# Layer-normed multi-head attention followed by a top-two routed expert layer

A Trainium2 kernel in raw Bass, and a series of changes to it. Each change is traced through the code, then its result is given.

`plan` builds one ordered list of steps, `o.steps`, and records for each step that has an increment the semaphore and the count that mark its completion; every engine function walks that list, runs its own steps and waits on `at(...)` for the others. The first phase normalizes tokens into fp16 high and low halves, runs attention and the output projection, and routes each token to two of eight experts. The expert phase has NSLOT = 71 slots of 128 tokens: `gather` fetches rows into `xg`, `mxt` transposes them into `xT`, `mgu` multiplies by the first weights, `msig` to `mal` gate and split the result into `ah`, `mat` transposes it into `aTm`, and `mdn`, `myo` and `scatter` add the output. Buffers are slots in `arena` taken by slot index modulo their depth. PSUM banks are handed out by `take` and `leave`, which record the steps a new user of a bank must wait for.

## The inputs

The reference program's inputs, by name, type and shape:

~~~text
L0_attn_x: float32 [4, 1024, 512]
L0_attn_Wq: float32 [512, 512]
L0_attn_bq: float32 [512]
L0_attn_Wk: float32 [512, 512]
L0_attn_bk: float32 [512]
L0_attn_Wv: float32 [512, 512]
L0_attn_bv: float32 [512]
L0_attn_Wo: float32 [512, 512]
L0_attn_bo: float32 [512]
L0_ffn_gate_w: float32 [8, 512]
L0_ffn_w1: float32 [8, 704, 512]
L0_ffn_w2: float32 [8, 512, 352]
~~~

## The kernel

This version passes the check below. Parts that the changes do not touch are left out, as marked.

~~~python
import math
from contextlib import ExitStack
import numpy as np
import concourse.bass as bass
from concourse import mybir
P = 128
B, S, E = 4, 1024, 512
NT = B * S // P
H, D = 16, 32
NG = 4
NX, I = 8, 352
NSLOT = (2 * B * S) // P + NX - 1
IC = [128, 128, 96]
F32 = mybir.dt.float32
F16 = mybir.dt.float16
I32 = mybir.dt.int32
U32 = mybir.dt.uint32
ALU = mybir.AluOpType
ACT = mybir.ActivationFunctionType
AX = mybir.AxisListType.X
RMAX = bass.bass_isa.ReduceOp.max
XS = 1024.0
QDOWN = 2.0 ** -6
MASK = -1e30
W1N, W2N = 4 * 2 * I, 3 * E
WEND = NX * (W1N + W2N)
LAG = 4
J_ORDER = [0, 7, 1, 6, 2, 5, 3, 4]
AHEAD = 7
XDEEP = 3
ARENA = 50240
SLOPES = [2.0 ** (-0.5 * (h + 1)) for h in range(H)]
PASS = [(0, 0), (0, 1), (1, 0)]
PAIRS = [slice(0, 3, 2), slice(0, 4, 3), slice(1, 3)]
NU = 128 * B
WCHUNK = [(x, c) for x in range(NX) for c in range(4)] + [(x, 4 + c) for x in range(NX) for c in range(3)]
C_ID, C_U, C_ONE, C_REL, C_IOTA, C_SLOPE, C_ALPHA, C_TAU, C_END = 0, 128, 256, 384, 1408, 1416, 1432, 1436, 1436 + NSLOT
LW, LB, LG, MW, MB_, MG = range(6)
BND, SW, IW, SQ, IQ, SG, IG, CV, SQQ, CK, T0, CO, NQ = range(6, 19)
M1, M2, L1, L2, S1, I1, S2, I2, BA, SA, IA, NG1, GA, IY = range(20, 34)
LWC = 34
LWO, MWO, SWO, IWO = range(40, 44)
def unit(u):
    p, small = u // 8 % 4, u % 2
    return u // 128, u // 32 % 4, p if small else 7 - p, u // 2 % 4, (u // 8) % 2, (u // 32) % 2
def turn_parts(u):
    j = unit(u)[2]
    p = min(j, 7 - j)
    if u % 2:
        return [(0, p + 1, 0, 2)]
    if p == 0:
        return [(0, 4, 1, 1), (4, 8, 5, 1)]
    return [(0, p + 1, 1, 2)] + [(c, min(j + 1, c + 4), p + 1 + c, 1) for c in range(p + 1, j + 1, 4)]
def pv_work(j):
    return ([(kt, 0, 2 * kt, 2 * P) for kt in range(j + 1)]
            + [(kt, P, j + 1 + kt, P) for kt in range(j + 1, 8 - j)])
def half_place(b, half, i):
    return i % 3 if b else half * 4 + i
def half_before(b, half, i):
    if b == 0:
        return None
    if i == 3:
        return b, half, 0
    if half:
        return b, 0, 3 if i == 0 else i
    if b == 1:
        return 0, 0, i
    return b - 1, 1, 3 if i == 0 else i
def out_slot(b, i):
    return i % (6 if b == B - 1 else 2)
def slot_before(b, i):
    n = 6 if b == B - 1 else 2
    if i >= n:
        return b, i - n
    if b == 0 or i >= 2:
        return None
    return b - 1, 6 + i
class Order:
    def __init__(self):
        self.steps, self.total, self.count = [], {}, {}
        self.size = {"S": 2, "T": 2, "O": 1, "M": 2, "Y": 2}
        self.turn = dict.fromkeys(self.size, 0)
        self.bank, self.emptied, self.tenant = {}, {}, {}
    def add(self, kind, *key, sem=None, inc=1):
        self.steps.append((kind, *key))
        if inc:
            name = sem or kind
            self.total[name] = self.total.get(name, 0) + inc
            self.count[(kind, *key)] = name, self.total[name]
    def take(self, name, *key):
        i = self.turn[name] % self.size[name]
        self.turn[name] += 1
        self.bank[key] = i
        self.emptied[key] = self.tenant.get((name, i), [])
    def leave(self, name, key, *steps):
        self.tenant[(name, self.bank[key])] = list(steps)
def plan():
# ... lines 98 to 101 left out
    def lock():
        while held[0]:
            yield
        held[0] = True
    def flush():
        while later:
            later.pop(0)()
    def take_m(*key):
        if len(later) > 1:
            flush()
        o.take("M", *key)
    def lighter(n):
        m = max(load.values())
        for e in load:
            load[e] = max(load[e], m - 2.0)
        en = "act" if load["act"] <= load["dve"] else "dve"
        load[en] += 0.19 + n / (1200 if en == "act" else 960)
        return en[0]
    def ln_load(b, half):
        for i in range(4):
            add("xload", b, half, i, sem=f"x{i}{int(not b and half)}", inc=16)
    def ln_stats(b, half):
        for i in range(4):
            add("bn", b, half, i)
            load["dve"] += 0.7
            yield
        add("rsq", b, half)
        add("newton", b, half)
    def ln_tile(b, half, i):
        add("xn", b, half, i)
        add("xnh", b, half, i)
        add("xnl", b, half, i)
        load["dve"] += 0.4
        load["act"] += 0.7
    def ln_turn(b, half, i):
        add("xnd", b, half, i, sem=f"xnd{half_place(b, half, i)}", inc=16)
        key = "xtp", b, half, i
        take_m(*key)
        add(*key)
        def rest():
            en = lighter(512) if b else "a"
            add("xt", b, half, i, en, sem="xt" + en)
            o.count["xt", b, half, i] = o.count["xt", b, half, i, en]
            o.leave("M", key, ("xt", b, half, i))
        later.append(rest)
    def ln_gate(b):
        yield from lock()
        take_m("gate", b)
        for part in range(4):
            if part:
                yield
            add("gate", b, part, inc=part == 3)
        held[0] = False
        def rest():
            add("lg", b)
            o.leave("M", ("gate", b), ("lg", b))
        later.append(rest)
# ... lines 159 to 167 left out
        def rest():
            add("qk32", b, g, qk, half)
            o.leave("M", key, ("qk32", b, g, qk, half))
            load["act"] += 0.7
            load["dve"] += 0.4
# ... lines 173 to 177 left out
    def stack(b, g):
        for h in range(4):
            add("stack", b, g, h, sem=f"stack{(b * NG + g) % 2}{h}", inc=48)
# ... lines 181 to 189 left out
        def rest():
            load["dve"] += 0.7
            add("vsb", b, g, half)
            o.leave("M", key, ("vsb", b, g, half))
        later.append(rest)
    tpv = {}
    def score(u):
        o.take("S", "score", u)
        add("score", u)
        add("mx", u)
        o.leave("S", ("score", u), ("mx", u))
        load["dve"] += 0.14 + P * (unit(u)[2] + 1) / 960
    def exps(u):
        add("exp", u)
        load["act"] += 0.28 + P * (unit(u)[2] + 1) / 1200
    def turned(u):
        for i, (c0, c1, at, gap) in enumerate(turn_parts(u)):
            o.take("T", "tr", u, i)
            add("tr", u, i)
            en = lighter((c1 - c0) * P)
            add("pt", u, i, en, sem="pt" + en)
            o.count["pt", u, i] = o.count["pt", u, i, en]
            o.leave("T", ("tr", u, i), ("pt", u, i))
        if u % 8 == 7:
            add("rx", u)
            load["dve"] += 0.5
    def values(u):
        n = len(pv_work(unit(u)[2]))
        o.take("O", "pv", u)
        for i in range(n):
            add("pv", u, i, inc=i == n - 1)
            if i < 6 and i + 1 < n:
                yield
        o.count["pv", u] = o.count["pv", u, n - 1]
        add("rt", u)
        tpv[u] = True
    def scaled(u):
        tpv.pop(u)
        b, g, j = unit(u)[:3]
        add("rsb", u)
        add("a32", u)
        o.leave("O", ("pv", u), ("a32", u))
        load["act"] += 0.4
        load["dve"] += 0.4
        add("aT", u)
        ready[(b, g, j)] = ready[(b, g, 7 - j)] = now[0] + 2
    ready, now = {}, [0]
    def o_load(b, i):
        add("oload", b, i, sem=f"res{out_slot(b, i)}", inc=16)
        add("xbo", b, i)
# ... lines 240 to 248 left out
        def rest():
            load["dve"] += 0.7
            add("y", b, i)
            o.leave("M", key, ("y", b, i))
        later.append(rest)
    def o_store(b, i):
        add("ostore", b, i, sem=f"yd{out_slot(b, i)}", inc=16)
    n_raw = [0]
    raw_before = [None, None]
    def w_load(what, i):
        k = n_raw[0] % 2
        n_raw[0] += 1
        add("wload", what, i, sem=f"raw{k}", inc=16)
        o.bank["wload", what, i] = k
        o.emptied["wload", what, i] = raw_before[k]
        raw_before[k] = ("wmax" if what == "max" else "wsl", i)
    def w_max():
        w_load("max", 0)
        w_load("max", 1)
        for i in range(len(WCHUNK)):
            for _ in range(2):
                yield
            add("wmax", i)
            load["dve"] += 0.7
            if i + 2 < len(WCHUNK):
                w_load("max", i + 2)
# ... lines 275 to 289 left out
    def w_scales():
        add("wtop")
        add("wgmax")
        yield
        for part in range(5):
            add("wscale", part, inc=part == 4)
            if part < 4:
                yield
        yield
# ... lines 299 to 334 left out
    def win(lo):
        add("win", lo, inc=0)
        yield
# ... lines 338 to 357 left out
    def ln_all(b):
        yield from ln_steps(b)
        yield from ln_gate(b)
        yield
# ... lines 362 to 470 left out
    now[0] += 2
    while any(next(job[4], jobs) is None for job in jobs):
        flush()
    flush()
    s1, m1 = o.tenant["S", 1], o.tenant["M", 1]
    o.tenant["S", 1] = s1 + m1
    o.tenant["Y", 0], o.tenant["Y", 1] = o.tenant["O", 0], o.tenant["M", 0]
    o.turn["T"] = o.turn["S"] = 0
    def gather(s):
        add("gather", s, sem=f"xg{s % XDEEP}", inc=16)
    def turn_x(s):
        add("mxt", s, sem=f"mxt{s % XDEEP}", inc=16)
    def up(s):
        o.take("S", "mgu", s)
        add("mgu", s)
    def gated(s):
        add("msig", s)
        add("mglu", s)
        o.leave("S", ("mgu", s), ("mglu", s))
        add("mah", s)
        add("mal", s)
    def turn_a(s):
        add("mat", s, sem=f"mat{s % (AHEAD + 1)}", inc=16)
    def down(s):
        o.take("Y", "mdn", s)
        add("mdn", s)
        add("myo", s)
        o.leave("Y", ("mdn", s), ("myo", s))
        add("scatter", s, inc=16)
    add("experts", inc=0)
    for s in range(XDEEP - 1):
        gather(s)
        turn_x(s)
    for s in range(NSLOT + AHEAD):
        if s + XDEEP - 1 < NSLOT:
            gather(s + XDEEP - 1)
            turn_x(s + XDEEP - 1)
        if s < NSLOT:
            up(s)
        if 1 <= s <= NSLOT:
            turn_a(s - 1)
        if s < NSLOT:
            gated(s)
        if s >= AHEAD:
            down(s - AHEAD)
    return o
class Once:
    def __init__(self, engine):
        self.engine, self.made = engine, {}
    def wait_ge(self, sem, value):
        if self.made.get(sem.name, 0) < value:
            self.made[sem.name] = value
            self.engine.wait_ge(sem, value)
def program(nc, T):
    ctx = ExitStack()
    with ctx:
        build(nc, ctx, T)
def build(nc, ctx, T):
    o = plan()
    def sb(name, shape, dt):
        return ctx.enter_context(nc.sbuf_tensor(name, shape, dt))
    def ps(name, shape, dt):
        return ctx.enter_context(nc.psum_tensor(name, shape, dt))
    def dram(name, shape, dt):
        return nc.dram_tensor(name, shape, dt, kind="Internal").ap()
    plain = ["csth", "bias", "w0", "w1", "w2", "w3", "w4", "cst", "bb", "tokid", "z0", "z", "zmax", "pad",
             "dstep", "pstep", "win1_0", "win1_1", "win1_2", "win2_0", "win2_1", "win2_2"]
    sems = {n: ctx.enter_context(nc.semaphore("s_" + n)) for n in [*plain, *o.total]}
    def at(*step):
        name, value = o.count[step]
        return sems[name], value
    xn_d = dram("xn_d", [(NT + 1) * P, 2 * E], F16)
    list_d = dram("list_d", [NSLOT * P, 2], I32)
    w1_d = dram("w1_d", [P, 2, NX * W1N], F16)
    w2_d = dram("w2_d", [P, 2, NX * W2N], F16)
    arena = ctx.enter_context(nc.sbuf_tensor("arena", [P, ARENA], F32))
    names = "abcd"
    def place(at_, shape, dt):
        n = 1
        for d in shape[1:]:
            n *= d
        words = n // 2 if dt == F16 else n
        v = arena[:, at_:at_ + words]
        if dt != F32:
            v = v.bitcast(dt)
        if len(shape) > 2:
            k = names[:len(shape) - 1]
            v = v.rearrange(f"p ({' '.join(k)}) -> p {' '.join(k)}", **dict(zip(k, shape[1:])))
        return v, at_ + words
# ... lines 560 to 593 left out
    EARLY = to
# ... lines 595 to 605 left out
    assert to > WEND
    aT, to = place(to, [P, 2, 4, S], F16)
    LATE = to
    wo, to = place(to, [P, 2, 4, E], F16)
    bob, to = place(to, [P, E], F32)
    xb, to = place(to, [P, 4, E], F32)
    res, to = place(to, [P, 2, E], F32)
    assert to <= ARENA, to
    to = WEND
    xg, to = place(to, [P, XDEEP, 2 * E], F16)
    xT, to = place(to, [P, XDEEP, 8, P], F16)
    ex, to = place(to, [P, 2, I], F32)
    ac, to = place(to, [P, 2, I], F32)
    ah, to = place(to, [P, 3, 2, 3 * P], F16)
    aTm, to = place(to, [P, AHEAD + 1, 6, P], F16)
    yo, to = place(to, [P, 2, E], F32)
    assert to <= LATE, to
    GU = [ps(f"S{i}", [P, 1024], F32) for i in range(2)]
    SBK = [GU[0], GU[1][:, 0:512]]
    TB = [ps(f"T{i}", [P, 512], F32) for i in range(2)]
    OB = ps("O", [P, 512], F32)
    MBK = [ps("M", [P, 512], F32), GU[1][:, 512:1024]]
    YB = [OB, MBK[0]]
    rawA = PT.rearrange("p a h k c -> p (a h k c)")[:, 0:8192]
    rawW = rawA[:, 0:6144].rearrange("p (c n) -> p c n", c=4)
    rawO = rawA[:, 6144:8192].rearrange("p (c n) -> p c n", c=4)
    weights = arena[:, 0:WEND].bitcast(F16)
    XH = [xh[:, k, :] for k in range(3)] + [st[:, k, :] for k in range(4)]
    XH.append(hl[:, 0, :, :].rearrange("p a n -> p (a n)")[:, 0:2 * E])
    def col(i, n=1):
        return sc[:, i:i + n]
    def x_place(b, half, i):
        return xb[:, i, :] if b or not half else ring[i // 2 * 2][:, i % 2 * E:(i % 2 + 1) * E]
    def out_place(s):
        return res[:, s, :] if s < 2 else xb[:, s - 2, :]
    def w_rows(i):
        x, c = WCHUNK[i]
        return (2 * I, P) if c < 4 else (E, IC[c - 4])
    N = NT * NX
    tmp = xb[:, :, :].rearrange("p a n -> p (a n)")
    def t3(i):
        return tmp[:, i * N:(i + 1) * N].rearrange("p (t e) -> p t e", t=NT)
    pr = t3(0)
    LOW = [0, EARLY1, EARLY, WEND]
    def pieces(lo, hi):
        out = []
        for i in range(2):
            for x in range(NX):
                for d, n, base in ((w1_d, W1N, 0), (w2_d, W2N, 2 * NX * W1N)):
                    f = base + (i * NX + x) * n
                    if lo <= f // 2 + n // 2 - 1 < hi:
                        out.append((f, n, d, i, x))
        return sorted(out, key=lambda p: p[0])
# ... lines 659 to 663 left out
    LASTV = [("pv", NU - 1), ("pv", NU - 9)]
    def sync(sp):
        on = Once(sp)
        sp.dma_start(idh[:, :], T["cH"]).then_inc(sems["csth"], 16)
        for step in o.steps:
            kind, *key = step
            if kind == "xload":
                b, half, i = key
                t = b * 8 + half * 4 + i
                if b:
                    on.wait_ge(*at("xnl", *((b, 0) if half else (b - 1, 1) if b > 1 else (0, 0)), i))
                sp.dma_start(x_place(b, half, i), T["x"][t * P:(t + 1) * P, :]).then_inc(at(*step)[0], 16)
                if (b, half, i) == (0, 1, 3):
                    sp.dma_start(bcol[:, :], T["bcol"]).then_inc(sems["bias"], 16)
                    sp.dma_start(gwf[:, :, :], T["gw"]).then_inc(sems["bias"], 16)
                    for c in range(4):
                        sp.dma_start(rawW[:, c, :], T["wqkvT"][:, c, :]).then_inc(sems[f"w{c}"], 16)
                    sp.dma_start(rawO, T["woT"]).then_inc(sems["w4"], 16)
                    sp.dma_start(cF[:, :], T["cF"]).then_inc(sems["cst"], 16)
                    on.wait_ge(sems["z0"], 1)
                    zero = rexp[:, :, :].rearrange("p a n -> p (a n)").bitcast(F16)[:, 0:256]
                    for c in range(4):
                        sp.dma_start(xn_d[NT * P:, c * 256:(c + 1) * 256], zero).then_inc(sems["z"], 16)
                        sp.dma_start(T["out"][NT * P:, c * P:(c + 1) * P], rexp[:, 0, 0:P]).then_inc(sems["z"], 16)
            elif kind == "xnd" and key[0]:
# ... lines 689 to 703 left out
            elif kind == "oload":
# ... lines 705 to 708 left out
                if s > 1:
                    on.wait_ge(*at("listr"))
                    on.wait_ge(*at("route", 16))
                sp.dma_start(out_place(s), T["x"][t * P:(t + 1) * P, :]).then_inc(at(*step)[0], 16)
            elif kind == "ostore":
                b, i = key
                t = b * 8 + J_ORDER[i]
                on.wait_ge(*at("y", b, i))
                sp.dma_start(T["out"][t * P:(t + 1) * P, :], out_place(out_slot(b, i))).then_inc(at(*step)[0], 16)
            elif kind == "wload":
                x, c = WCHUNK[key[1]]
                n, rows = w_rows(key[1])
                if o.emptied[step]:
                    on.wait_ge(*at(*o.emptied[step]))
                src = T["w1T"][x][:, c, :] if c < 4 else T["w2T"][x, (c - 4) * P:(c - 4) * P + rows, :]
                sp.dma_start(raw[0:rows, o.bank[step], 0:n], src).then_inc(at(*step)[0], 16)
            elif kind == "wstore":
                x, c = WCHUNK[key[0]]
                n = w_rows(key[0])[0]
                on.wait_ge(*at("wsl", *key))
                f = x * W1N + c * 2 * I if c < 4 else x * W2N + (c - 4) * E
                sp.dma_start((w1_d if c < 4 else w2_d)[:, :, f:f + n], hl[:, 0, :, 0:n]).then_inc(sems["wd"], 16)
            elif kind == "lists1":
                on.wait_ge(*at("lists0"))
# ... lines 733 to 738 left out
            elif kind == "win":
# ... lines 740 to 749 left out
                    on.wait_ge(*at("listr"))
                else:
                    on.wait_ge(*at("pv", NU - 1))
                    on.wait_ge(*at("rt", NU - 1))
                    on.wait_ge(*at("aT", NU - 1))
                    on.wait_ge(*at("tr", NU - 1, 0))
                for f, n, d, i, x in pieces(LOW[key[0]], LOW[key[0] + 1]):
                    name = f"win{2 if f >= 2 * NX * W1N else 1}_{key[0]}"
                    sp.dma_start(weights[:, f:f + n], d[:, i, x * n:(x + 1) * n]).then_inc(sems[name], 16)
            elif kind == "mxt":
                s, = key
                on.wait_ge(*at("gather", s))
                if s >= XDEEP:
                    on.wait_ge(*at("mgu", s - XDEEP))
                sp.dma_start_transpose(xT[:, s % XDEEP, :, :], xg[:, s % XDEEP, :]).then_inc(at(*step)[0], 16)
            elif kind == "mat":
                s, = key
                v = s % (AHEAD + 1)
                on.wait_ge(sems["pad"], 1)
                on.wait_ge(*at("mal", s))
                if s > AHEAD:
                    on.wait_ge(*at("mdn", s - AHEAD - 1))
                sp.dma_start_transpose(aTm[:, v, :, :],
                                       ah[:, s % 3, :, :].rearrange("p i n -> p (i n)")).then_inc(at(*step)[0], 16)
    def tensor(pe):
        on = Once(pe)
        reg = {}
        for step in o.steps:
            kind, *key = step
            if kind == "xtp":
                on.wait_ge(*at("xnl", *key))
                on.wait_ge(sems["csth"], 16)
                for s in o.emptied[step]:
                    on.wait_ge(*at(*s))
                tz = MBK[o.bank[step]][:, :].bitcast(F16)
                k = half_place(*key)
                for c in range(8):
                    tp = pe.transpose(tz[:, c * P:(c + 1) * P], XH[k][:, c * P:(c + 1) * P], idh[:, :])
                tp.then_inc(sems["xtp"], 1)
            elif kind == "gate":
                b, part = key
                z = MBK[o.bank["gate", b]]
                if part == 0:
                    on.wait_ge(*at("gwl"))
                    for s in o.emptied["gate", b]:
                        on.wait_ge(*at(*s))
                for tt in (2 * part, 2 * part + 1):
                    on.wait_ge(*at("xt", b, tt // 4, tt % 4))
                    n = 0
                    for a, w_ in PASS:
                        for c in range(4):
                            tg = pe.matmul(z[:, tt * 8:tt * 8 + 8], xnT[:, a, c, tt * P:(tt + 1) * P], gwh[:, w_, c, :],
                                           start=(n == 0), stop=(n == 11))
                            n += 1
                if part == 3:
                    tg.then_inc(sems["gate"], 1)
            elif kind == "qk":
                b, g, qk, half, third = key
                z = MBK[o.bank["qk", b, g, qk, half]]
                if third == 0:
                    on.wait_ge(*at("wql", 3))
                    for i in range(4):
                        on.wait_ge(*at("xt", b, half, i))
                    for s in o.emptied["qk", b, g, qk, half]:
                        on.wait_ge(*at(*s))
                f = qk * E + g * P
                w_, a = PASS[third]
                for c in range(4):
                    tp = pe.matmul(z[:, :], wqkv[:, w_, c, f:f + P], xnT[:, a, c, half * 512:half * 512 + 512],
                                   start=(third == 0 and c == 0), stop=(third == 2 and c == 3))
                if third == 2:
                    tp.then_inc(sems["qk"], 1)
            elif kind == "v":
                b, g, half, i = key
                z = MBK[o.bank["v", b, g, half]]
                if i == 0:
                    on.wait_ge(*at("wql", 3))
                    for t in range(4):
                        on.wait_ge(*at("xt", b, half, t))
                    for s in o.emptied["v", b, g, half]:
                        on.wait_ge(*at(*s))
                k = 4 * half + i
                n = 0
                for a, w_ in PASS:
                    for c in range(4):
                        tp = pe.matmul(z[:, i * P:(i + 1) * P], xnT[:, a, c, k * P:(k + 1) * P],
                                       wqkv[:, w_, c, 2 * E + g * P:2 * E + (g + 1) * P], start=(n == 0), stop=(n == 11))
                        n += 1
                if i == 3:
                    tp.then_inc(sems["v"], 1)
            elif kind == "score":
                u, = key
# ... lines 842 to 847 left out
                for n0 in range(0, w, 512):
                    n1 = min(w, n0 + 512)
                    tp = pe.matmul(z[:, n0:n1], stk[par][0:96, h, 0, j * P:(j + 1) * P], stk[par][0:96, h, 1, n0:n1],
                                   start=True, stop=True)
                tp.then_inc(sems["score"], 1)
            elif kind == "tr":
                u, i = key
# ... lines 855 to 859 left out
                for c in range(c0, c1):
                    tp = pe.transpose(z[:, (c - c0) * P:(c - c0 + 1) * P], ring[u % 4][:, c * P:(c + 1) * P], idf)
                tp.then_inc(sems["tr"], 1)
            elif kind == "pv":
                u, i = key
# ... lines 865 to 878 left out
                if i == len(work) - 1:
                    tp.then_inc(sems["pv"], 1)
            elif kind == "rt":
                u, = key
                k = unit(u)[4]
                on.wait_ge(*at("rx", u))
                for i in range(2):
                    tp = pe.transpose(OB[:, (2 + i) * P:(3 + i) * P], rexp[:, k, i * P:(i + 1) * P], idf)
                tp.then_inc(sems["rt"], 1)
            elif kind == "o":
                b, i, third = key
# ... lines 890 to 901 left out
                if third == 2:
                    tp.then_inc(sems["o"], 1)
            elif kind == "rank":
                on.wait_ge(*at("route", 11))
                for s in o.emptied["rank",]:
                    on.wait_ge(*at(*s))
                z = MBK[o.bank["rank",]]
                A = pr.rearrange("p t e -> p (t e)")
                pe.matmul(z[:, 0:N], cF[:, C_U:C_U + P], A, start=True, stop=True)
                pe.matmul(z[:, N:2 * N], cF[:, C_ONE:C_ONE + P], A, start=True, stop=True).then_inc(sems["rank"], 1)
            elif kind == "experts":
                on.wait_ge(*at("aT", NU - 1))
                on.wait_ge(*at("route", 16))
            elif kind == "mgu":
                s, = key
                y = GU[o.bank[step]]
                for x in o.emptied[step]:
                    on.wait_ge(*at(*x))
                on.wait_ge(*at("mxt", s))
                for k in range(3):
                    if n_win[1, k]:
                        on.wait_ge(sems[f"win1_{k}"], n_win[1, k])
                reg[s] = pe.value_load(off[0:1, 0, s:s + 1], min_val=0, max_val=(NX - 1) * W1N)
                n = 0
                for a, w_ in PASS:
                    for c in range(4):
                        for i in range(2):
                            tp = pe.matmul(
                                y[:, i * 512:i * 512 + I], xT[:, s % XDEEP, 4 * a + c, :],
                                weights[:, bass.ds(reg[s] + (w_ * NX * W1N + c * 2 * I + i * I), I)],
                                start=(n == 0), stop=(n == 11))
                        n += 1
                tp.then_inc(sems["mgu"], 1)
            elif kind == "mdn":
                s, = key
                v = s % (AHEAD + 1)
                z = YB[o.bank[step]]
                for x in o.emptied[step]:
                    on.wait_ge(*at(*x))
                on.wait_ge(*at("mat", s))
                for k in range(3):
                    if n_win[2, k]:
                        on.wait_ge(sems[f"win2_{k}"], n_win[2, k])
                r2 = pe.value_load(off[0:1, 1, s:s + 1], min_val=0, max_val=(NX - 1) * W2N)
                k = 0
                for a, w_ in PASS:
                    for c, n in enumerate(IC):
                        tp = pe.matmul(
                            z[:, :], aTm[0:n, v, 3 * a + c, :],
                            weights[0:n, bass.ds(r2 + (2 * NX * W1N + w_ * NX * W2N + c * E), E)],
                            start=(k == 0), stop=(k == 8))
                        k += 1
                tp.then_inc(sems["mdn"], 1)
    def vector(dve):
        on = Once(dve)
        made = [0]
        def then(ins):
            made[0] += 1
            ins.then_inc(sems["dstep"], 1)
            on.wait_ge(sems["dstep"], made[0])
        def scales(src, s, inv, least):
            a, b, c = (col(i).bitcast(I32) for i in (src, s, inv))
            low = float((127 + least) << 23)
            then(dve.tensor_scalar(c, a, 0x7F800000, None, ALU.bitwise_and))
            then(dve.tensor_scalar(c, c, low, None, ALU.max))
            then(dve.tensor_scalar(b, c, -1.0, float(268 << 23), ALU.mult, ALU.add))
            then(dve.tensor_scalar(c, c, float(14 << 23), None, ALU.subtract))
        def top(i, src):
            return dve.tensor_reduce(col(i), src, AX, ALU.max, apply_absolute_value=True)
# ... lines 971 to 978 left out
        SH, SB = [P, NT, NX], [P, NSLOT, NX]
        def bc(x, axis, shape):
            return x.unsqueeze(axis).to_broadcast(shape)
        def route(part):
            if part == 0:
                on.wait_ge(*at("lg", B - 1))
                on.wait_ge(sems["tokid"], 16)
                on.wait_ge(*at("wscale", 4))
                for half in range(2):
# ... lines 988 to 991 left out
                then(dve.tensor_reduce(mx, logits[:, :, :], AX, ALU.max))
                dve.tensor_tensor(pr, logits[:, :, :], bc(mx, 2, SH), ALU.subtract).then_inc(sems["route"], 1)
            elif part == 1:
                on.wait_ge(*at("rex"))
# ... lines 996 to 1073 left out
        for step in o.steps:
# ... lines 1075 to 1235 left out
            elif kind == "wmax":
                i, = key
                n, rows = w_rows(i)
                on.wait_ge(*at("wload", "max", i))
                dve.tensor_reduce(mcol[0:rows, i:i + 1], raw[0:rows, o.bank["wload", "max", i], 0:n], AX, ALU.max,
                                  apply_absolute_value=True).then_inc(sems["wmax"], 1)
            elif kind == "wtop":
                on.wait_ge(*at("wmax", len(WCHUNK) - 1))
                then(dve.tensor_reduce(col(L1), mcol[:, 0:32], AX, ALU.max))
                dve.tensor_reduce(col(L2), mcol[:, 32:56], AX, ALU.max).then_inc(sems["wtop"], 1)
            elif kind == "wscale":
                part, = key
# ... lines 1248 to 1262 left out
            elif kind == "wsl":
# ... lines 1264 to 1267 left out
                dve.scalar_tensor_tensor(hl[0:rows, 0, 1, 0:n], raw[0:rows, o.bank["wload", "split", i], 0:n], s[0:rows],
                                         hl[0:rows, 0, 0, 0:n], ALU.mult, ALU.subtract).then_inc(sems["wsl"], 1)
            elif kind == "route":
                route(key[0])
# ... lines 1272 to 1277 left out
            elif kind == "mglu":
                s, = key
                m, y = s % 2, GU[o.bank["mgu", s]]
                G, U = y[:, 0:I], y[:, 512:512 + I]
                on.wait_ge(*at("msig", s))
                then(dve.scalar_tensor_tensor(ex[:, m, :], G, col(I1), ex[:, m, :], ALU.mult, ALU.mult))
                dve.scalar_tensor_tensor(ac[:, m, :], U, col(GA), ex[:, m, :], ALU.mult,
                                         ALU.mult).then_inc(sems["mglu"], 1)
            elif kind == "mal":
                s, = key
                m = s % 2
                on.wait_ge(*at("mah", s))
                dve.tensor_tensor(ah[:, s % 3, 1, 0:I], ac[:, m, :], ah[:, s % 3, 0, 0:I],
                                  ALU.subtract).then_inc(sems["mal"], 1)
    def scalar(act):
        on = Once(act)
        act.dma_start(bvb[:, :], T["bv"].partition_broadcast(P)).then_inc(sems["bb"], 16)
        act.dma_start(bob[:, :], T["bo"].partition_broadcast(P)).then_inc(sems["bb"], 16)
        act.dma_start(tokid[:, :], T["cI"]).then_inc(sems["tokid"], 16)
        for step in o.steps:
            kind, *key = step
            if kind == "xnh":
                b, half, i = key
                on.wait_ge(*at("xn", *key))
                if half_before(*key):
                    on.wait_ge(*at("xtp", *half_before(*key)))
                    on.wait_ge(*at("xnd", *half_before(*key)))
                act.activation(XH[half_place(*key)][:, 0:E], x_place(b, half, i), ACT.Copy).then_inc(sems["xnh"], 1)
            elif kind == "xnd" and not key[0]:
                b, half, i = key
                t = b * 8 + half * 4 + i
                on.wait_ge(*at("xnl", *key))
                act.dma_start(xn_d[t * P:(t + 1) * P, :], XH[half_place(*key)]).then_inc(at(*step)[0], 16)
            elif kind == "xt" and key[3] == "a":
                b, half, i, _ = key
# ... lines 1313 to 1317 left out
                act.activation(xnT[:, :, :, tt * P:(tt + 1) * P].rearrange("p a c n -> p (a c) n"),
                               tz.rearrange("p (c n) -> p c n", c=8), ACT.Copy).then_inc(sems["xta"], 1)
            elif kind == "wqh":
                c, = key
                on.wait_ge(sems[f"w{c}"], 16)
                on.wait_ge(*at("scales", 0))
                act.activation(wqkv[:, 0, c, :], rawW[:, c, :], ACT.Copy, scale=col(SW)).then_inc(sems["wqh"], 1)
            elif kind == "gwh":
                on.wait_ge(sems["bias"], 32)
                on.wait_ge(*at("scales", 1))
                act.activation(gwh[:, 0, :, :].rearrange("p c n -> p (c n)"), gwf[:, :, :].rearrange("p c n -> p (c n)"),
                               ACT.Copy, scale=col(SG)).then_inc(sems["gwh"], 1)
            elif kind == "woh":
                on.wait_ge(sems["w4"], 16)
                on.wait_ge(*at("scales", 2))
                act.activation(wo[:, 0, :, :].rearrange("p c n -> p (c n)"), rawA[:, 6144:8192], ACT.Copy,
# ... lines 1334 to 1354 left out
            elif kind == "pt" and key[2] == "a":
# ... lines 1356 to 1362 left out
                act.activation(PT[:, k, h, to_:to_ + gap * (c1 - c0 - 1) + 1:gap, :],
                               TB[o.bank["tr", u, i]][:, 0:n].rearrange("p (c n) -> p c n", n=P),
                               ACT.Copy).then_inc(sems["pta"], 1)
            elif kind == "rsb":
                u, = key
                on.wait_ge(*at("rt", u))
                if u >= 8:
                    on.wait_ge(*at("a32", u - 8))
                act.activation(Rsb[:, :], OB[:, 2 * P:4 * P], ACT.Copy).then_inc(sems["rsb"], 1)
            elif kind == "wsh":
                i, = key
# ... lines 1374 to 1383 left out
            elif kind == "rex":
                on.wait_ge(*at("route", 0))
                act.activation(pr, pr, ACT.Exp).then_inc(sems["rex"], 1)
            elif kind == "experts":
                on.wait_ge(*at("pv", NU - 1))
                on.wait_ge(*at("rt", NU - 1))
                on.wait_ge(*at("aT", NU - 1))
                for i in range(8):
                    on.wait_ge(*at("o", B - 1, i, 2))
                on.wait_ge(*at("listr"))
            elif kind == "msig":
                s, = key
                m = s % 2
                on.wait_ge(*at("mgu", s))
                if s >= 2:
                    on.wait_ge(*at("mal", s - 2))
                act.activation(ex[:, m, :], GU[o.bank["mgu", s]][:, 0:I], ACT.Sigmoid,
                               scale=col(I1)).then_inc(sems["msig"], 1)
            elif kind == "mah":
                s, = key
                m = s % 2
                on.wait_ge(*at("mglu", s))
                if s >= 3:
                    on.wait_ge(*at("mat", s - 3))
                act.activation(ah[:, s % 3, 0, 0:I], ac[:, m, :], ACT.Copy).then_inc(sems["mah"], 1)
            elif kind == "myo":
                s, = key
                m = s % 2
                on.wait_ge(*at("mdn", s))
                if s >= 2:
                    on.wait_ge(*at("scatter", s - 2))
                act.activation(yo[:, m, :], YB[o.bank["mdn", s]][:, :], ACT.Copy,
                               scale=tl[:, s, 1:2].bitcast(F32)).then_inc(sems["myo"], 1)
    def gpsimd(pool):
        on = Once(pool)
        made = [0]
        def then(ins):
            made[0] += 1
            ins.then_inc(sems["pstep"], 1)
            on.wait_ge(sems["pstep"], made[0])
        pool.memset(rexp[:, :, :], 0.0).then_inc(sems["z0"], 1)
        for step in o.steps:
            kind, *key = step
            if kind == "newton":
# ... lines 1428 to 1430 left out
                for _ in range(3):
# ... lines 1432 to 1434 left out
                    then(pool.tensor_tensor(r, r, u, ALU.mult))
                pool.tensor_scalar(w, r, XS, None, ALU.mult).then_inc(sems["newton"], 1)
            elif kind == "xnl":
                b, half, i = key
                k = half_place(*key)
                on.wait_ge(*at("xnh", *key))
                pool.tensor_tensor(XH[k][:, E:2 * E], x_place(b, half, i), XH[k][:, 0:E],
                                   ALU.subtract).then_inc(sems["xnl"], 1)
            elif kind == "gtops":
                on.wait_ge(*at("tops"))
                pool.partition_all_reduce(col(3, 3), col(0, 3), P, RMAX).then_inc(sems["gtops"], 1)
            elif kind == "gotop":
                on.wait_ge(*at("otop"))
                pool.partition_all_reduce(col(MWO), col(LWO), P, RMAX).then_inc(sems["gotop"], 1)
            elif kind == "wgmax":
                on.wait_ge(*at("wtop"))
                pool.partition_all_reduce(col(M1, 2), col(L1, 2), P, RMAX).then_inc(sems["wgmax"], 1)
            elif kind == "qkl":
                b, g, qk, half = key
                lo, hi = half * 512, half * 512 + 512
                on.wait_ge(*at("qkh", *key))
                pool.tensor_tensor(st[:, 2 * qk + 1, lo:hi], t32[:, 0, :], st[:, 2 * qk, lo:hi],
                                   ALU.subtract).then_inc(sems["qkl"], 1)
            elif kind == "aT":
                u, = key
# ... lines 1460 to 1465 left out
                then(pool.tensor_copy(d0, a32[:, :, :]))
                pool.tensor_tensor(d1, a32[:, :, :], d0, ALU.subtract).then_inc(sems["aT"], 1)
            elif kind == "xbo":
                b, i = key
                buf = out_place(out_slot(b, i))
                on.wait_ge(*at("oload", b, i))
                on.wait_ge(sems["bb"], 32)
                pool.tensor_tensor(buf, buf, bob[:, :], ALU.add).then_inc(sems["xbo"], 1)
            elif kind == "lists0":
                on.wait_ge(sems["tokid"], 16)
                then(pool.memset(tl[:, :, :], 0))
                pool.tensor_copy(tl[:, :, 0], tokid[:, NT:NT + 1].to_broadcast([P, NSLOT])).then_inc(sems["lists0"], 1)
            elif kind == "listw":
                t, = key
                on.wait_ge(*at("route", 15))
                on.wait_ge(*at("lists1"))
                for i in range(2):
                    pool.indirect_dma_start(
                        out=list_d, out_offset=bass.IndirectOffsetOnAxis(slot[:, i, t:t + 1].bitcast(U32), 0),
                        in_=pair[:, i, t, :], in_offset=None).then_inc(sems["listw"], 16)
            elif kind == "experts":
                on.wait_ge(*at("pv", NU - 1))
                on.wait_ge(*at("rt", NU - 1))
                on.wait_ge(*at("listr"))
                on.wait_ge(sems["z"], 128)
                for b in range(B):
                    for half in range(2):
                        for i in range(4):
                            on.wait_ge(*at("xnd", b, half, i))
                pool.memset(ah[:, :, :, I:], 0.0).then_inc(sems["pad"], 1)
            elif kind == "gather":
                s, = key
                if s >= XDEEP:
                    on.wait_ge(*at("mxt", s - XDEEP))
                pool.indirect_dma_start(
                    out=xg[:, s % XDEEP, :], out_offset=None, in_=xn_d,
                    in_offset=bass.IndirectOffsetOnAxis(tl[:, s, 0:1].bitcast(U32), 0)).then_inc(at(*step)[0], 16)
            elif kind == "scatter":
                s, = key
                on.wait_ge(*at("myo", s))
                if s:
                    on.wait_ge(*at("scatter", s - 1))
                else:
                    for i in range(2, 8):
                        on.wait_ge(*at("ostore", B - 1, i))
                pool.indirect_dma_start(
                    out=T["out"], out_offset=bass.IndirectOffsetOnAxis(tl[:, s, 0:1].bitcast(U32), 0),
                    in_=yo[:, s % 2, :], in_offset=None, compute_op=ALU.add).then_inc(sems["scatter"], 16)
        on.wait_ge(*at("scatter", NSLOT - 1))
    block = ctx.enter_context(nc.Block())
    @block.sync
    def _(e):
        sync(e)
    @block.tensor
    def _(e):
        tensor(e)
    @block.vector
    def _(e):
        vector(e)
    @block.scalar
    def _(e):
        scalar(e)
    @block.gpsimd
    def _(e):
        gpsimd(e)
# ... lines 1531 to 1544 left out
def layout(a):
    A = np.ascontiguousarray
    def kt(w):
        n = w.shape[0]
        return A(w.T.reshape(4, P, n).transpose(1, 0, 2))
# ... lines 1550 to 1564 left out
def kernel(**inputs):
    import concourse.bacc as bacc
    from concourse.bass_utils import run_bass_kernel_spmd as run
    nc = bacc.Bacc("TRN2", target_bir_lowering=False, num_devices=1)
    arrays = {f"in_{k}": v for k, v in layout({k: np.asarray(v) for k, v in inputs.items()}).items()}
    T = {k[3:]: nc.dram_tensor(k, v.shape, mybir.dt.from_np(v.dtype), kind="ExternalInput").ap()
         for k, v in arrays.items()}
    T["out"] = nc.dram_tensor("out", [(NT + 1) * P, E], F32, kind="ExternalOutput").ap()
    program(nc, T)
    r = run(nc, [arrays], core_ids=[0])
    return np.asarray(r.results[0]["out"])[:B * S].reshape(B, S, E)
~~~

## The check

Each version is built for the chip and then run in the instruction-level simulator with its race detector on. The run must end, and the outputs must be finite and agree with the reference within bounds. A version can fail by a data race (a PSUM bank conflict among them), a semaphore race, a deadlock, NaN or inf, wrong values, a read of memory that it has not written, or a refusal by the build. The simulator fills memory that was never written with NaN and refuses most reads of bytes that still belong to an earlier tile.

## Change 1, to the kernel above

~~~diff
--- before.py
+++ after.py
@@ -490,7 +490,13 @@
         add("mah", s)
         add("mal", s)
     def turn_a(s):
-        add("mat", s, sem=f"mat{s % (AHEAD + 1)}", inc=16)
+        o.take("T", "mat", s)
+        add("mat", s)
+        add("mac", s)
+        o.leave("T", ("mat", s), ("mac", s))
+    done = [0]
+    def behind(s):
+        return max(2, AHEAD - max(0, s - 14) // 11)
     def down(s):
         o.take("Y", "mdn", s)
         add("mdn", s)
@@ -498,12 +504,14 @@
         o.leave("Y", ("mdn", s), ("myo", s))
         add("scatter", s, inc=16)
     add("experts", inc=0)
+    for s in range(XDEEP):
+        gather(s)
     for s in range(XDEEP - 1):
-        gather(s)
         turn_x(s)
     for s in range(NSLOT + AHEAD):
+        if s + XDEEP < NSLOT:
+            gather(s + XDEEP)
         if s + XDEEP - 1 < NSLOT:
-            gather(s + XDEEP - 1)
             turn_x(s + XDEEP - 1)
         if s < NSLOT:
             up(s)
~~~

The change has `turn_a` take a `T` bank and plan `mat` and a new `mac` step on semaphores of their own with increments of one, and it issues each `gather` from 2 on one trip earlier. Two things are to be checked: whether the values that `at("mat", s)` yields match what `sync`'s `dma_start_transpose` adds, and whether `gather(s + XDEEP)` refills its `xg` slot only after `mxt` has read it.

`add("mat", s)` uses the default increment of one, so `at("mat", s)` yields the one semaphore `mat` and the value s + 1. `sync` still ends each `dma_start_transpose` with `.then_inc(at(*step)[0], 16)`, so transposes 0, 1 and 2 carry it to 16, 32 and 48. `mah` 3 runs `on.wait_ge(*at("mat", s - 3))`, which is `mat` >= 1, and then rewrites `ah` slot 0, the source of transpose 0.

Transposes 1 and 2 wait for `pad` and their own `mal`, not for transpose 0, and both are planned ahead of `mah` 3, so all three can be in flight. The Trainium skill's page "DMA: Bandwidth & Descriptors" says only the full 16 means landed, and that transfers sharing a semaphore fill each other's counts. The wait can be met by any of them: a semaphore race. `mdn` 0 has the same fault, but is planned at trip 7, after `mah` 3 at trip 3.

`gather` 3 waits for 16 on `mxt0`, whose steps still count by 16, so slot 0 of `xg` is refilled after its transpose. That place holds.

Verdict: it fails with a semaphore race.

Result: the version failed with a semaphore race.

~~~text
SemaphoreRace: Activation (I-31992) waits for semaphore $228 s_mat >= 1, which can be met by SP (I-872) (incremented it to 16) and also by SP (I-882) (incremented it to 48): on hardware the wait may pass after either.
~~~

## Change 2, to the kernel above

~~~diff
--- before.py
+++ after.py
@@ -477,9 +477,12 @@
     o.tenant["Y", 0], o.tenant["Y", 1] = o.tenant["O", 0], o.tenant["M", 0]
     o.turn["T"] = o.turn["S"] = 0
     def gather(s):
-        add("gather", s, sem=f"xg{s % XDEEP}", inc=16)
+        add("gather", s, sem=f"xg{s % 3}", inc=16)
     def turn_x(s):
-        add("mxt", s, sem=f"mxt{s % XDEEP}", inc=16)
+        o.take("T", "mxt", s)
+        add("mxt", s)
+        add("mxc", s)
+        o.leave("T", ("mxt", s), ("mxc", s))
     def up(s):
         o.take("S", "mgu", s)
         add("mgu", s)
@@ -490,7 +493,10 @@
         add("mah", s)
         add("mal", s)
     def turn_a(s):
-        add("mat", s, sem=f"mat{s % (AHEAD + 1)}", inc=16)
+        o.take("T", "mat", s)
+        add("mat", s)
+        add("mac", s)
+        o.leave("T", ("mat", s), ("mac", s))
     def down(s):
         o.take("Y", "mdn", s)
         add("mdn", s)
~~~

The change has `turn_x` and `turn_a` take `T` banks and plan `mxt`, `mxc`, `mat` and `mac` with unit increments, leaving the engine functions as they are. Two things are to be checked: whether the counts `mgu` and `gather` wait for on `mxt` imply that transpose has landed, and whether the counts `mdn` and `mah` wait for on `mat` imply the same for `aTm` and `ah`.

`turn_x` plans `mxt` with an increment of one, so `at("mxt", s)` yields the single semaphore `mxt` and the value s + 1. `sync` still adds 16 for each `dma_start_transpose`, so `mxt` 0, 1 and 2 carry it to 16, 32 and 48. They are planned in the prologue and trip 0, and the guard `if s >= XDEEP` exempts them from any `mgu` wait; each needs only its own `gather`. All three can be in flight together.

`gather` 3, at trip 1, runs `on.wait_ge(*at("mxt", s - XDEEP))`, which is `mxt` >= 1, then overwrites `xg` slot 0, which `mxt` 0 reads. The Trainium skill's page "DMA: Bandwidth & Descriptors" says a count below the full 16 does not tell which bytes have landed. `mxt` 2 can meet this wait as well as `mxt` 0: a semaphore race. `mgu` 0 asks for the same count.

`mat` carries the same fault: `mah` 3 and `mdn` 0 wait for >= 1 where `sync` adds 16. Those steps are planned at trips 3 and 7, so `gather` 3 comes before them.

Verdict: it fails with a semaphore race.

Result: the version failed with a semaphore race.

~~~text
SemaphoreRace: Pool (I-33606) waits for semaphore $218 s_mxt >= 1, which can be met by SP (I-862) (incremented it to 16) and also by SP (I-866) (incremented it to 48): on hardware the wait may pass after either.
~~~

## Change 3, to the kernel above

~~~diff
--- before.py
+++ after.py
@@ -490,7 +490,10 @@
         add("mah", s)
         add("mal", s)
     def turn_a(s):
-        add("mat", s, sem=f"mat{s % (AHEAD + 1)}", inc=16)
+        o.take("T", "mat", s)
+        add("mat", s)
+        add("mac", s)
+        o.leave("T", ("mat", s), ("mac", s))
     def down(s):
         o.take("Y", "mdn", s)
         add("mdn", s)
@@ -616,7 +619,7 @@
     xT, to = place(to, [P, XDEEP, 8, P], F16)
     ex, to = place(to, [P, 2, I], F32)
     ac, to = place(to, [P, 2, I], F32)
-    ah, to = place(to, [P, 3, 2, 3 * P], F16)
+    ah, to = place(to, [P, 2, 2, I], F16)
     aTm, to = place(to, [P, AHEAD + 1, 6, P], F16)
     yo, to = place(to, [P, 2, E], F32)
     assert to <= LATE, to
@@ -762,15 +765,6 @@
                 if s >= XDEEP:
                     on.wait_ge(*at("mgu", s - XDEEP))
                 sp.dma_start_transpose(xT[:, s % XDEEP, :, :], xg[:, s % XDEEP, :]).then_inc(at(*step)[0], 16)
-            elif kind == "mat":
-                s, = key
-                v = s % (AHEAD + 1)
-                on.wait_ge(sems["pad"], 1)
-                on.wait_ge(*at("mal", s))
-                if s > AHEAD:
-                    on.wait_ge(*at("mdn", s - AHEAD - 1))
-                sp.dma_start_transpose(aTm[:, v, :, :],
-                                       ah[:, s % 3, :, :].rearrange("p i n -> p (i n)")).then_inc(at(*step)[0], 16)
     def tensor(pe):
         on = Once(pe)
         reg = {}
@@ -932,13 +926,24 @@
                                 start=(n == 0), stop=(n == 11))
                         n += 1
                 tp.then_inc(sems["mgu"], 1)
+            elif kind == "mat":
+                s, = key
+                for x in o.emptied[step]:
+                    on.wait_ge(*at(*x))
+                on.wait_ge(*at("mal", s))
+                tz = TB[o.bank[step]][:, :].bitcast(F16)
+                for c, n in enumerate(IC):
+                    for i in range(2):
+                        f = (2 * c + i) * P
+                        tp = pe.transpose(tz[0:n, f:f + P], ah[:, s % 2, i, c * P:c * P + n], idh[:, :])
+                tp.then_inc(sems["mat"], 1)
             elif kind == "mdn":
                 s, = key
                 v = s % (AHEAD + 1)
                 z = YB[o.bank[step]]
                 for x in o.emptied[step]:
                     on.wait_ge(*at(*x))
-                on.wait_ge(*at("mat", s))
+                on.wait_ge(*at("mac", s))
                 for k in range(3):
                     if n_win[2, k]:
                         on.wait_ge(sems[f"win2_{k}"], n_win[2, k])
@@ -947,7 +952,7 @@
                 for a, w_ in PASS:
                     for c, n in enumerate(IC):
                         tp = pe.matmul(
-                            z[:, :], aTm[0:n, v, 3 * a + c, :],
+                            z[:, :], aTm[0:n, v, 2 * c + a, :],
                             weights[0:n, bass.ds(r2 + (2 * NX * W1N + w_ * NX * W2N + c * E), E)],
                             start=(k == 0), stop=(k == 8))
                         k += 1
@@ -1287,8 +1292,17 @@
                 s, = key
                 m = s % 2
                 on.wait_ge(*at("mah", s))
-                dve.tensor_tensor(ah[:, s % 3, 1, 0:I], ac[:, m, :], ah[:, s % 3, 0, 0:I],
-                                  ALU.subtract).then_inc(sems["mal"], 1)
+                dve.tensor_tensor(ah[:, m, 1, :], ac[:, m, :], ah[:, m, 0, :], ALU.subtract).then_inc(sems["mal"], 1)
+            elif kind == "mac":
+                s, = key
+                v = s % (AHEAD + 1)
+                tz = TB[o.bank["mat", s]][:, :].bitcast(F16)
+                on.wait_ge(*at("mat", s))
+                if s > AHEAD:
+                    on.wait_ge(*at("mdn", s - AHEAD - 1))
+                dve.tensor_copy(aTm[:, v, 0:4, :].rearrange("p c n -> p (c n)"), tz[:, 0:512])
+                dve.tensor_copy(aTm[0:96, v, 4:6, :].rearrange("p c n -> p (c n)"),
+                                tz[0:96, 512:768]).then_inc(sems["mac"], 1)
     def scalar(act):
         on = Once(act)
         act.dma_start(bvb[:, :], T["bv"].partition_broadcast(P)).then_inc(sems["bb"], 16)
@@ -1403,9 +1417,9 @@
                 s, = key
                 m = s % 2
                 on.wait_ge(*at("mglu", s))
-                if s >= 3:
-                    on.wait_ge(*at("mat", s - 3))
-                act.activation(ah[:, s % 3, 0, 0:I], ac[:, m, :], ACT.Copy).then_inc(sems["mah"], 1)
+                if s >= 2:
+                    on.wait_ge(*at("mat", s - 2))
+                act.activation(ah[:, m, 0, :], ac[:, m, :], ACT.Copy).then_inc(sems["mah"], 1)
             elif kind == "myo":
                 s, = key
                 m = s % 2
@@ -1492,7 +1506,6 @@
                     for half in range(2):
                         for i in range(4):
                             on.wait_ge(*at("xnd", b, half, i))
-                pool.memset(ah[:, :, :, I:], 0.0).then_inc(sems["pad"], 1)
             elif kind == "gather":
                 s, = key
                 if s >= XDEEP:
~~~

The change moves the transpose of `ah` from a DMA to `pe.transpose` into `TB`, adds a vector copy `mac` into `aTm`, and shrinks `ah` to two unpadded slots. Two things are to be checked: whether `mdn` reads only `aTm` rows and tiles that `mat` and `mac` have written, and whether the waits on `mat`, `mac` and `mdn` free `ah`, `TB` and `aTm` only after their last readers.

`mat` writes `tz[0:n, f:f + P]` with f = (2c + i) * 128: tiles 0 to 3 on 128 partitions, tiles 4 and 5 on 96. `mac` copies `tz[:, 0:512]` into `aTm` tiles 0 to 3 and `tz[0:96, 512:768]` into rows 0 to 95 of tiles 4 and 5. `mdn` waits for `mac` and reads `aTm[0:n, v, 2 * c + a, :]`, 96 rows at c = 2, so every row it reads is written. One increment closes each group; the Trainium skill's page "PSUM — Partial Sum Buffer" says VectorE's queue is strict FIFO and matmuls complete in program order.

`mah` s waits for `mat` s - 2 before rewriting `ah` slot s % 2, and `mal` s follows `mah` s. `mat` alternates the two T banks, so from s = 2 its `emptied` list names `mac` s - 2, that bank's reader. `mac` s waits for `mdn` s - 8 before refilling `aTm` slot s % 8; they are planned at trips s + 1 and s - 1. Each slot and bank is rewritten after its last reader.

Verdict: it passes the check.

Result: the version passed the check.
